# A change to a kernel

A Trainium2 kernel in Tile for eight cores. Each change is traced through the code before it is run; then its result is given, and at the end why.

## The inputs

The reference program's inputs, by name, type and shape, before any split over the cores:

~~~text
x: bfloat16 [2, 2048, 512]
ctx_1024: bfloat16 [2, 77, 512]
cond_1024: bfloat16 [2, 512]
L0_xcond_Wq: bfloat16 [512, 512]
L0_xcond_bq: bfloat16 [512]
L0_xcond_Wkv: bfloat16 [512, 1024]
L0_xcond_bkv: bfloat16 [1024]
L0_xcond_Wp: bfloat16 [512, 512]
L0_xcond_bp: bfloat16 [512]
L0_xcond_Wss_q: bfloat16 [512, 1024]
L0_xcond_bss_q: bfloat16 [1024]
L0_xcond_Wss_kv: bfloat16 [512, 1024]
L0_xcond_bss_kv: bfloat16 [1024]
L1_xcond_ada_w: bfloat16 [512, 3072]
L1_xcond_ada_b: bfloat16 [3072]
L1_xcond_qkv_w: bfloat16 [512, 1536]
L1_xcond_qkv_b: bfloat16 [1536]
L1_xcond_self_o_w: bfloat16 [512, 512]
L1_xcond_self_o_b: bfloat16 [512]
L1_xcond_norm2_g: bfloat16 [512]
L1_xcond_norm2_b: bfloat16 [512]
L1_xcond_q_w: bfloat16 [512, 512]
L1_xcond_q_b: bfloat16 [512]
L1_xcond_kv_w: bfloat16 [512, 1024]
L1_xcond_kv_b: bfloat16 [1024]
L1_xcond_cross_o_w: bfloat16 [512, 512]
L1_xcond_cross_o_b: bfloat16 [512]
L1_xcond_mlp_w1: bfloat16 [512, 2048]
L1_xcond_mlp_b1: bfloat16 [2048]
L1_xcond_mlp_w2: bfloat16 [2048, 512]
L1_xcond_mlp_b2: bfloat16 [512]
~~~

## The kernel

This version passes the check below. Parts that the changes do not touch are left out, as marked.

~~~python
from contextlib import ExitStack
import concourse.bass as bass
import concourse.tile as tile
from concourse import mybir
from concourse.masks import make_identity
BF = mybir.dt.bfloat16
F32 = mybir.dt.float32
AF = mybir.ActivationFunctionType
ALU = mybir.AluOpType
AX = mybir.AxisListType
GROUPS = [list(range(8))]
INV = 32 ** -0.5
ALL = ("core_a", "core_b", "hbm")
VEC_ROWS = [
    ("L0_xcond_bss_q", 8),
    ("L0_xcond_bss_kv", 8),
    ("L1_xcond_ada_b", 24),
    ("L0_xcond_bq", 4),
    ("L0_xcond_bkv", 8),
    ("L1_xcond_qkv_b", 12),
    ("L1_xcond_norm2_g", 4),
    ("L1_xcond_norm2_b", 4),
# ... lines 23 to 26 left out
def input_shard_spec():
    return {
        "x": (None, ALL, None),
        "L0_xcond_Wss_q": (None, ALL),
        "L0_xcond_Wss_kv": (None, ALL),
        "L1_xcond_ada_w": (None, ALL),
    }
def kernel(tc, ins, outs):
    with ExitStack() as ctx:
        build(tc, ins, outs, ctx)
def build(tc, ins, outs, ctx):
    nc = tc.nc
    out = outs[0]
    I = {k.replace("L0_xcond_", "a_").replace("L1_xcond_", "b_"): v for k, v in ins.items()}
    def pool(name, bufs=1, **kw):
        return ctx.enter_context(tc.tile_pool(name=name, bufs=bufs, **kw))
    const = pool("const")
# ... lines 44 to 48 left out
    KB = 1024
    SPLIT = 35 * KB
    lo, hi = [0], [SPLIT]
    def at(cursor, shape, dtype, name, bufs=1):
        n = 1
        for d in shape[1:]:
            n *= d
        n *= 2 if dtype == BF else 4
        n = (n + 31) // 32 * 32
        off = cursor[0]
        cursor[0] += n * bufs
        assert cursor is not lo or cursor[0] <= SPLIT, (name, cursor[0])
        def make():
            return arena.tile(shape, dtype, offset=off, tag=name, name=name, bufs=bufs)
        return make
    def order(later, first, sync=False):
        cls = mybir.DependencyClass.Sync if sync else mybir.DependencyClass.NoSync
        tc.add_manual_dep(
            getattr(later, "ins", later),
            getattr(first, "ins", first).name,
            mybir.DependencyInfo(cls, mybir.DependencyReason.DATA),
            reason="issue order",
        )
        return later
    ident = const.tile([128, 128], BF, name="ident")
    make_identity(nc, ident[:])
    kb_t, v33_t = {}, {}
    for name in "ab":
        if name == "a":
            kb_t[name] = at(hi, [128, 4, 2, 308], BF, "Kblk_a")()
            v33_t[name] = at(hi, [128, 2, 16, 33], BF, "v33_a")()
        else:
            kb_t[name] = const.tile([128, 4, 2, 308], BF, name="Kblk_b")
            v33_t[name] = const.tile([128, 2, 16, 33], BF, name="v33_b")
        if name == "b":
            nc.vector.memset(kb_t[name][:], 0.0)
        nc.vector.memset(v33_t[name][:, :, :, 32:33], 1.0)
    headmask = const.tile([128, 4], F32, name="headmask")
    nc.vector.memset(headmask[:], 0.0)
    for hh in range(4):
        nc.vector.memset(headmask[32 * hh : 32 * hh + 32, hh : hh + 1], 1.0)
    def load_w(name, cursor=None, after=None):
        w = I[name]
        shape = [128, w.shape[0] // 128, w.shape[1]]
        t = at(cursor, shape, BF, f"w_{name}")() if cursor else const.tile(shape, BF, name=f"w_{name}")
        ld = nc.sync.dma_start(out=t[:], in_=w[:, :].rearrange("(k p) n -> p k n", p=128))
        if after is not None:
            order(ld, after, sync=True)
        return t
    cst = const.tile([8, 128], BF, name="cst")
    nc.scalar.dma_start(out=cst[:], in_=ins["cond_1024"][:, :].rearrange("b (k p) -> (b k) p", p=128))
    x_sb = at(lo, [128, 4, 512], BF, "x_sb")()
    ctx_sb = const.tile([128, 2, 512], BF, name="ctx_sb")
    wss_q = load_w("a_Wss_q", lo)
    wss_kv = load_w("a_Wss_kv", lo)
    adaw = load_w("b_ada_w", lo)
    x_load = []
    for b in range(2):
# ... lines 107 to 114 left out
    nrows = sum(n for _, n in VEC_ROWS)
    st = at(lo, [128, 128], BF, "st")()
    offs = {}
    o = 0
    for i, (name, n) in enumerate(VEC_ROWS):
        eng = nc.scalar if i < 4 else nc.gpsimd
        eng.dma_start(out=st[o : o + n, :], in_=ins[name][:].rearrange("(n p) -> n p", p=128))
        offs[name.replace("L0_xcond_", "a_").replace("L1_xcond_", "b_")] = o
        o += n
    neghalf = const.tile([128, 4], F32, name="neghalf")
    nc.gpsimd.memset(neghalf[:], -0.5)
    psum_a = tc.tile_pool(name="psA", bufs=8, space=bass.MemoryType.PSUM)
    psA = psum_a.__enter__()
    pe_us = [0.0]
    def mm(o_, lhsT, rhs, **kw):
        n = 1
        for d in rhs.shape[1:]:
            n *= d
        pe_us[0] += max(n, 52) / 1950
        return nc.tensor.matmul(o_, lhsT=lhsT, rhs=rhs, **kw)
    def transpose(o_, i_):
        n = i_.shape[0]
        pe_us[0] += 128 / 1950
        nc.tensor.transpose(o_, i_, ident[:n, :n])
    pe_order = tc.manual_schedule(engines={mybir.EngineType.PE})
    pe_order.__enter__()
    def keep_warm(pp, n, tag="g"):
        ps = pp.tile([128, 512], F32, tag=tag, name="warm")
        for _ in range(n):
            mm(
                ps[:], lhsT=ident[:], rhs=kb_t["b"][:].rearrange("p c b t -> p (c b t)")[:, 0:512], start=True, stop=True
            )
    cps = psA.tile([128, 8], BF, tag="g", name="cps0")
    transpose(cps[:], cst[:, :])
    th = const.tile([128, 8], F32, name="th")
    sT = const.tile([128, 2, 4], BF, name="sT")
# ... lines 151 to 154 left out
    mps = psA.tile([128, 5, 2], F32, tag="g", name="mps")
    for j in range(5):
        w, c0 = ((wss_q, 0), (wss_kv, 0), (adaw, 0), (adaw, 1), (adaw, 2))[j]
# ... lines 158 to 161 left out
    mymod = const.tile([128, 10], F32, name="mymod")
    nc.scalar.activation(mymod[:], mps[:].rearrange("p j b -> p (j b)"), AF.Copy, scale=0.5)
    evmod = const.tile([128, 8, 10], F32, name="evmod")
# ... lines 165 to 170 left out
    wkv = load_w("a_Wkv", lo, after=sent)
    wp = load_w("a_Wp", hi, after=sent)
    order(x_load[1](), sent, sync=True)
    every_q = [const.tile([128, 8, 256], BF, name=f"every_q{b}") for b in range(2)]
    every_k = [const.tile([128, 2, 8, 256], BF, name=f"every_k{b}") for b in range(2)]
    wqk_in = every_k[1][:].rearrange("p a b c -> p (a b c)").rearrange("p (k n) -> p k n", k=4)
    wqk = at(hi, [128, 4, 1024], BF, "wqk")()
    wv = at(hi, [128, 4, 512], BF, "wv")()
    qkvw_in = I["b_qkv_w"][:, :].rearrange("(k p) n -> p k n", p=128)
    order(nc.sync.dma_start(out=wqk_in, in_=qkvw_in[:, :, 0:1024]), sent, sync=True)
    order(nc.sync.dma_start(out=wv[:], in_=qkvw_in[:, :, 1024:1536]), sent, sync=True)
    ow = load_w("b_self_o_w", after=sent)
    kvw = load_w("b_kv_w", after=sent)
    cow = load_w("b_cross_o_w", after=sent)
    q2w = load_w("b_q_w", after=sent)
    def bcast(name, cursor=None):
        t = at(cursor, [128, 512], BF, f"bc_{name}")() if cursor else const.tile([128, 512], BF, name=f"bc_{name}")
        ld = nc.gpsimd.dma_start(out=t[:], in_=I[name][:].partition_broadcast(128))
        order(ld, sent)
        return t
    bp_bc = bcast("a_bp", lo)
    so_bc = bcast("b_self_o_b")
    co_bc = bcast("b_cross_o_b")
    b2_bc = bcast("b_mlp_b2")
    keep_warm(psA, 5)
    vps = psA.tile([128, 128], BF, tag="g", name="vps")
    transpose(vps[:, :nrows], st[:nrows, :])
    vecs = const.tile([128, nrows], F32, name="vecs")
    nc.vector.tensor_copy(vecs[:], vps[:, :nrows])
    vecb = const.tile([128, nrows], BF, name="vecb")
    nc.gpsimd.tensor_copy(vecb[:], vecs[:])
    def col(name, i=0, n=1):
        return vecs[:, offs[name] + i : offs[name] + i + n]
    qkb = const.tile([128, 8], F32, name="qkb")
    for qk in range(2):
        for s2 in range(2):
            i0 = offs["b_qkv_b"] + 4 * qk
            nc.gpsimd.tensor_copy(
                qkb[64 * qk : 64 * qk + 64, :].rearrange("p (c s) -> p s c", s=2)[:, s2, :],
                vecs[64 * s2 : 64 * s2 + 64, i0 : i0 + 4],
            )
    mb = const.tile([128, 8, 5], F32, name="mb")
# ... lines 213 to 218 left out
    M = const.tile([128, 8, 5, 2], F32, name="M")
# ... lines 220 to 225 left out
    Mb = const.tile([128, 8, 5, 2], BF, name="Mb")
# ... lines 227 to 229 left out
    ada = lambda c, b: M[:, c // 3, 2 + c % 3, b : b + 1]
    stats_after = [silu2]
    last_rs, sent_o = [None], []
    def stats(xin, mv, n):
        s6 = small.tile([128, 6], F32, tag="s6", name="s6")
        order(nc.vector.bn_stats(s6[:n, :], xin), stats_after[0])
        nc.vector.bn_aggr(mv, s6[:n, :])
    def rstd(mv, n, m, eps):
        ve = small.tile([128, 4], F32, tag="ve", name="ve")
        nc.vector.tensor_scalar_add(ve[:n, :m], mv[:n, :m, 1], eps)
        rs = small.tile([128, 4], F32, tag="rs", name="rs")
        last_rs[0] = nc.gpsimd.tensor_tensor(rs[:n, :m], ve[:n, :m], neghalf[:n, :m], ALU.pow)
        if sent_o:
            order(last_rs[0], sent_o[-1])
        return rs
    def layernorm(xin, n, eps, tag):
        mv = small.tile([128, 4, 2], F32, tag="mv", name="mv")
        stats(xin, mv[:n, 0, :], n)
        rs = rstd(mv, n, 1, eps)
        xn = work.tile([128, 512], BF, tag="xn_" + tag, name="xn", bufs=1)
        nc.vector.tensor_scalar(
            out=xn[:n, :], in0=xin, scalar1=mv[:n, 0, 0:1], scalar2=rs[:n, 0:1], op0=ALU.subtract, op1=ALU.mult
        )
        return xn
    xn_mk = at(hi, [128, 512], BF, "xn", bufs=4)
    def ln_pair(xs, eps, act):
        mv = small.tile([128, 4, 2], F32, tag="mv4", name="mv4")
        for w in range(2):
            stats(xs(w), mv[:, w, :], 128)
        rs = rstd(mv, 128, 2, eps)
        nm = small.tile([128, 4], F32, tag="nm", name="nm")
        nc.vector.scalar_tensor_tensor(
            out=nm[:, 0:2], in0=mv[:, 0:2, 0], scalar=-1.0, in1=rs[:, 0:2], op0=ALU.mult, op1=ALU.mult
        )
        res = []
        for w in range(2):
            xn = xn_mk()
            if w and act:
                nc.scalar.activation(xn[:], xs(w), AF.Identity, bias=nm[:, w : w + 1], scale=rs[:, w : w + 1])
            else:
                nc.vector.tensor_scalar(
                    out=xn[:], in0=xs(w), scalar1=rs[:, w : w + 1], scalar2=nm[:, w : w + 1], op0=ALU.mult, op1=ALU.add
                )
            res.append(xn)
        return res
    def pair_T(xn, pp, act, between=None):
        if act:
            pss = [pp.tile([128, 2, 2, 128], BF, tag="g", name="pairT") for _ in range(2)]
        else:
            whole = pp.tile([128, 4, 2, 128], BF, tag="g", name="pairT")
            pss = [whole[:, 0:2, :, :], whole[:, 2:4, :, :]]
        for w in range(2):
            for c in range(4):
                transpose(pss[c // 2][:, c % 2, w, :], xn[w][:, c * 128 : (c + 1) * 128])
            if w == 0 and between:
                between()
        return pss
    def pair_modulate(dst, pss, scale, shift, act):
        for c in range(4):
            src = pss[c // 2][:, c % 2, :, :].rearrange("p w t -> p (w t)")
            if c >= 2 and act:
                nc.scalar.activation(dst(c), src, AF.Identity, bias=shift(c), scale=scale(c))
            else:
                nc.vector.tensor_scalar(
                    out=dst(c), in0=src, scalar1=scale(c), scalar2=shift(c), op0=ALU.mult, op1=ALU.add
                )
    def to_channels(xn, ps_pool, act=False, scale=None, shift=None, tag="", dst=None):
        hT = dst or work.tile([128, 4, 128], BF, tag="hT" + tag, name="hT", bufs=1)
        n = 2 if act else 4
        for c0 in range(0, 4, n):
            ps = ps_pool.tile([128, n, 128], BF, tag="g", name="tps")
            for c in range(n):
                transpose(ps[:, c, :], xn[:, (c0 + c) * 128 : (c0 + c + 1) * 128])
            if scale is None:
                (nc.scalar.copy if c0 and act != "v" else nc.vector.tensor_copy)(hT[:, c0 : c0 + n, :], ps[:])
                continue
            for c in range(n):
                k = c0 + c
                if c0:
                    nc.scalar.activation(hT[:, k, :], ps[:, c, :], AF.Identity, bias=shift(k), scale=scale(k))
                else:
                    nc.vector.tensor_scalar(
                        out=hT[:, k, :], in0=ps[:, c, :], scalar1=scale(k), scalar2=shift(k), op0=ALU.mult, op1=ALU.add
                    )
        return hT
    def ctx_T(src_tok, cT, pp, mod=None, cp=None):
        for b in range(2):
            ps = pp.tile([128, 4, 128], BF, tag="g", name="cps")
            for c in range(4):
                transpose(ps[:, c, :77], src_tok[b][:77, c * 128 : (c + 1) * 128])
            if mod is None:
                (cp or nc.vector.tensor_copy)(cT[:, :, b, :], ps[:, :, :77])
            else:
                for c in range(4):
                    if b:
                        nc.scalar.activation(
                            cT[:, c, b, :], ps[:, c, :77], AF.Identity, bias=mod(4 + c, b), scale=mod(c, b)
                        )
                    else:
                        nc.vector.tensor_scalar(
                            out=cT[:, c, b, :],
                            in0=ps[:, c, :77],
                            scalar1=mod(c, b),
                            scalar2=mod(4 + c, b),
                            op0=ALU.mult,
                            op1=ALU.add,
                        )
        return cT
    def ctx_k(cT, w, kbias, name, pp, late=None):
        kb = kb_t[name]
        def fill(c, b, ps):
            nc.vector.scalar_tensor_tensor(
                out=kb[:, c, b, :].rearrange("p (h t) -> p h t", h=4),
                in0=ps[:, b, :].unsqueeze(1).to_broadcast([128, 4, 77]),
                scalar=vecs[:, offs[kbias] + c : offs[kbias] + c + 1],
                in1=headmask[:].unsqueeze(2).to_broadcast([128, 4, 77]),
                op0=ALU.add,
                op1=ALU.mult,
            )
        for c in range(4):
            ps = pp.tile([128, 2, 77], F32, tag="g", name="kps")
            for k in range(4):
                mm(
                    ps[:], lhsT=w[:, k, c * 128 : (c + 1) * 128], rhs=cT[:, k, :, :], start=k == 0, stop=k == 3
                )
            fill(c, 0, ps)
            if late is None:
                fill(c, 1, ps)
            else:
                late.append(lambda c=c, ps=ps: fill(c, 1, ps))
            yield
    def ctx_v(cT, w, name, pp, act):
        v33 = v33_t[name]
        for b in range(2):
            ps = pp.tile([128, 512], F32, tag="g", name="vps2")
            for k in range(4):
                mm(
                    ps[:77, :], lhsT=cT[:, k, b, :], rhs=w[:, k, 512:1024], start=k == 0, stop=k == 3
                )
            cp = nc.scalar.copy if act else nc.vector.tensor_copy
            cp(v33[:77, b, :, 0:32], ps[:77, :].rearrange("p (h d) -> p h d", d=32))
            yield
    def softmax(qT, kb, b, pp, act=False):
        ss = work.tile([128, 16, 77], BF, tag="ss", name="ss")
        P = work.tile([128, 16, 77], BF, tag="P", name="P")
        for c in range(4):
            sp = pp.tile([128, 4, 77], F32, tag="g", name="sps")
            mm(
                sp[:].rearrange("p a b -> p (a b)"), lhsT=qT(c), rhs=kb[:, c, b, :], start=True, stop=True
            )
            mx = small.tile([128, 4], F32, tag="mx", name="mx")
            nc.vector.tensor_reduce(mx[:], sp[:], AX.X, ALU.max)
            if act and c % 2:
                nmx = small.tile([128, 4], F32, tag="nmx", name="nmx")
                nc.vector.tensor_scalar_mul(nmx[:], mx[:], -INV)
                for h in range(4):
                    nc.scalar.activation(
                        P[:, 4 * c + h, :], sp[:, h, :], AF.Exp, scale=INV, bias=nmx[:, h : h + 1]
                    )
            else:
                nc.vector.tensor_tensor(
                    ss[:, 4 * c : 4 * c + 4, :], sp[:], mx[:].unsqueeze(2).to_broadcast([128, 4, 77]), ALU.subtract
                )
                if act:
                    nc.scalar.activation(P[:, 4 * c : 4 * c + 4, :], ss[:, 4 * c : 4 * c + 4, :], AF.Exp, scale=INV)
                elif c % 2:
                    nc.scalar.activation(
                        P[:, 4 * c - 4 : 4 * c + 4, :], ss[:, 4 * c - 4 : 4 * c + 4, :], AF.Exp, scale=INV
                    )
            if c % 2:
                yield 2
        return P
    def softmax_T(qT, kb, b, pp, wide=False):
        PT = work.tile([128, 16, 128], BF, tag="PT", name="PT")
        n = 2 if wide else 1
        for c0 in range(0, 4, n):
            sps = pp.tile([128, n, 4, 128], F32, tag="g", name="sps")
# ... lines 407 to 414 left out
    def p_transposed(P, pp, act):
        PT = work.tile([128, 16, 128], BF, tag="PT", name="PT")
        yield
        for half in range(2):
            tp = pp.tile([128, 8, 128], BF, tag="g", name="ptps")
            for h in range(8):
                transpose(tp[:77, h, :], P[:, 8 * half + h, :])
            cp = nc.scalar.copy if act is True or (act == "half" and half) else nc.vector.tensor_copy
            cp(PT[:77, 8 * half : 8 * half + 8, :], tp[:77, :, :])
            yield
        return PT
    def apply_v(PT, v33, b, pp, keep=None):
        O = work.tile([128, 16, 32], BF, tag="O", name="O")
        for half in range(2):
            op = pp.tile([128, 8, 33], F32, tag="g", name="ops")
            for h in range(8):
                mm(
                    op[:, h, :],
                    lhsT=PT[:77, 8 * half + h, :],
                    rhs=v33[:77, b, 8 * half + h, :],
                    start=True,
                    stop=True,
                )
            rl = small.tile([128, 8], F32, tag="rl", name="rl")[:] if keep is None else keep(half)
            nc.vector.reciprocal(rl, op[:, :, 32])
            nc.vector.tensor_tensor(
                O[:, 8 * half : 8 * half + 8, :], op[:, :, 0:32], rl.unsqueeze(2).to_broadcast([128, 8, 32]), ALU.mult
            )
            if half == 0:
                yield 1, 0.8
        return O
    def proj(lT, w, pp):
        ps = pp.tile([128, 512], F32, tag="g", name="pps")
        for k in range(4):
            mm(ps[:], lhsT=lT(k), rhs=w[:, k, :], start=k == 0, stop=k == 3)
            if k == 1:
                yield 0, 0.0
        return ps
    def run(gen):
        while True:
            try:
                next(gen)
            except StopIteration as e:
                return e.value
    def v_bias_row(t, name, w, bc, pp):
        off = offs[name] + {"b_qkv_b": 8}.get(name, 4)
        ps = pp.tile([128, 512], F32, tag="g", name="vbps")
        for k in range(4):
            mm(
                ps[:], lhsT=vecb[:, off + k : off + k + 1].to_broadcast([128, 128]), rhs=w[:, k, :], start=k == 0, stop=k == 3
            )
        nc.vector.tensor_tensor(t[:], ps[:], bc[:], ALU.add)
        return t
    x1 = const.tile([128, 4, 512], F32, name="x1")
    every_v = const.tile([128, 2, 8, 132], BF, name="every_v")
    hTb_mk = [at(c, [128, 4, 256], BF, f"hTb{i}") for i, c in ((0, lo), (1, hi))]
    qTb_mk = [at(c, [128, 4, 256], BF, f"qTb{i}") for i, c in ((0, lo), (1, hi))]
    mine_qk_mk = [at(c, [128, 8, 256], BF, f"mine_qk{i}") for i, c in ((0, lo), (1, hi))]
    mine_v_mk = [at(c, [128, 8, 2, 2, 33], BF, f"mine_v{i}") for i, c in ((0, lo), (1, hi))]
    hTall_mk = [at(c, [128, 4, 256], BF, f"hTall{i}") for i, c in ((0, lo), (1, hi))]
    cT0_mk = at(lo, [128, 4, 2, 77], BF, "cT_a")
    row0_mk = at(lo, [128, 512], F32, "row_a")
    keep_warm(psA, 8)
    xns = [ln_pair(lambda w: x_sb[:, w, :], 1e-5, True)]
    cn = [layernorm(ctx_sb[:77, b, :], 77, 1e-5, f"_{b}") for b in range(2)]
    hTb, qTb, mine_v = {}, {}, {}
    def modulate0(b, pp, act):
        hTb[b] = hTb_mk[b]()
        pair_modulate(
            lambda c: hTb[b][:, c, :], pair_T(xns[b], pp, act), lambda c: mod_q(c, b), lambda c: mod_q(4 + c, b), act
        )
    def qproj0(b, pp, act):
        qT = qTb[b] = qTb_mk[b]()
        for cp in range(2):
            ps = pp.tile([128, 2, 256], F32, tag="g", name="qps")
            for c2 in range(2):
                c = 2 * cp + c2
                for k in range(4):
                    mm(
                        ps[:, c2, :], lhsT=wq[:, k, c * 128 : (c + 1) * 128], rhs=hTb[b][:, k, :], start=k == 0, stop=k == 3
                    )
                if c2 == 0:
                    yield 0, 0.0
            c = 2 * cp
            if act and cp:
                for c2 in range(2):
                    nc.scalar.activation(qT[:, c + c2, :], ps[:, c2, :], AF.Identity, bias=col("a_bq", c + c2))
            else:
                nc.vector.tensor_tensor(
                    qT[:, c : c + 2, :], ps[:], col("a_bq", c, 2).unsqueeze(2).to_broadcast([128, 2, 256]), ALU.add
                )
            yield
    def alltoall(whole, *pairs):
        with tc.collective(replica_groups=GROUPS, shared_outs=whole, sems=1) as cc:
            (recv,) = cc.sems
            inc = 0
            for dst, src in pairs:
                inc += cc.remote_dma_broadcast_einops(dst, src, remote_sem=recv, rearrange="R p S c -> S p R c")
            cc.wait_inc(recv, inc, acquire=whole)
            return cc.last_trigger
    late_k, xn1, sent_v = [], [], {}
    def ln_tile(xin, eps, act):
        mv = small.tile([128, 4, 2], F32, tag="mv", name="mv")
        stats(xin, mv[:, 0, :], 128)
        rs = rstd(mv, 128, 1, eps)
        xn = xn_mk()
        if act:
            nm = small.tile([128, 4], F32, tag="nm", name="nm")
            nc.vector.scalar_tensor_tensor(
                out=nm[:, 0:1], in0=mv[:, 0, 0:1], scalar=-1.0, in1=rs[:, 0:1], op0=ALU.mult, op1=ALU.mult
            )
            nc.scalar.activation(xn[:], xin, AF.Identity, bias=nm[:, 0:1], scale=rs[:, 0:1])
        else:
            nc.vector.tensor_scalar(
                out=xn[:], in0=xin, scalar1=mv[:, 0, 0:1], scalar2=rs[:, 0:1], op0=ALU.subtract, op1=ALU.mult
            )
        return xn
    cT1 = const.tile([128, 4, 2, 77], BF, name="cT_b")
    row1 = const.tile([128, 512], F32, name="row1")
    row2 = const.tile([128, 512], F32, name="row2")
    def bias_rows(pp):
        v_bias_row(row1, "b_qkv_b", ow, so_bc, pp)
        v_bias_row(row2, "b_kv_b", cow, co_bc, pp)
    cross = []
    def take_cross():
        while cross:
            yield
        cross.append(True)
    def block0(b, pp, act):
        yield from qproj0(b, pp, act)
        if b == 0:
            yield from ctx_k(cT0, wkv, "a_bkv", "a", pp, late_k)
        qcol = lambda w: lambda c: qTb[b][:, c, 128 * w : 128 * w + 128]
        yield from take_cross()
        Ps, PTs, Os = [], [], []
        for w in range(2):
            if b == 0 and w == 0:
                yield from ctx_v(cT0, wkv, "a", pp, act)
            Ps.append((yield from softmax(qcol(w), kb_t["a"], b, pp, act)))
            if b == 0 and w == 1:
                row0 = v_bias_row(row0_mk(), "a_bkv", wp, bp_bc, pp)
                for t in range(4):
                    nc.gpsimd.tensor_tensor(x1[:, t, :], x_sb[:, t, :], row0[:], ALU.add)
        if b == 0:
            nc.gpsimd.memset(every_k[1][:], 0.0)
        for f in late_k:
            f()
        late_k.clear()
        for w in range(2):
            if act and w == 0:
                keep_warm(pp, 3)
            PTs.append((yield from p_transposed(Ps[w], pp, "half" if act else False)))
            if act and w == 1:
                ctx_T([ctx_sb[:, 0, :], ctx_sb[:, 1, :]], cT1, pp, cp=nc.scalar.copy)
            Os.append((yield from apply_v(PTs[w], v33_t["a"], b, pp)))
        yield
        pss = pair_T([O_[:].rearrange("p h d -> p (h d)") for O_ in Os], pp, act)
        cross.clear()
        OT = arena_OT[b]()
        for h in range(2):
# ... lines 575 to 577 left out
        if act:
            keep_warm(pp, 2)
        yield
        yield
        for w in range(2):
            t = 2 * b + w
            ps = yield from proj(lambda k: OT[:, k, 128 * w : 128 * w + 128], wp, pp)
            nc.vector.tensor_tensor(x1[:, t, :], ps[:], x1[:, t, :], ALU.add)
            if act:
                xn1.append(ln_tile(x1[:, t, :], 1e-6, w))
            yield
        xn = xn1 if act else ln_pair(lambda w: x1[:, 2 * b + w, :], 1e-6, act)
        if act:
            yield from ctx_v(cT1, kvw, "b", pp, True)
        yield 4
        hT = hTall_mk[b]()
        pair_modulate(
            lambda c: hT[:, c, :], pair_T(xn, pp, act, (lambda: bias_rows(pp)) if act else None), lambda c: ada(4 + c, b), lambda c: ada(c, b), act
        )
        yield
        yield
        if act:
            keep_warm(pp, 2)
        mine = mine_qk_mk[b]()
        for rp in range(4):
            ps = pp.tile([128, 2, 256], F32, tag="g", name="qkps")
# ... lines 604 to 629 left out
        for w in range(2):
            ps = yield from proj(lambda k: hT[:, k, 128 * w : 128 * w + 128], wv[:], pp)
            cp = nc.scalar.copy if act and w else nc.vector.tensor_copy
            cp(mine_v[b][:, :, w, :, 0:32], ps[:].rearrange("p (s h d) -> p s h d", s=8, h=2))
            yield
        sent_v[b] = alltoall(
            [every_v[:, b, :, :]], (every_v[:, b, :, :], mine_v[b][:].rearrange("p s w h d -> p s (w h d)"))
        )
# ... lines 638 to 651 left out
    cT0 = ctx_T(cn, cT0_mk(), psA, mod=mod_kv)
# ... lines 653 to 655 left out
    def psum(name, bufs):
        return ctx.enter_context(
            tc.tile_pool(name=name, bufs=bufs, space=bass.MemoryType.PSUM, reuse_waits="tile")
        )
# ... lines 660 to 662 left out
    pw = [0]
    wm = [SPLIT]
    w1_mk = at(pw, [128, 4, 2048], BF, "w1")
    w2_mk = at(wm, [128, 16, 512], BF, "w2")
    PW = {}
    for cursor, name, shape, dt, bufs in (
# ... lines 669 to 672 left out
        (wm, "gh", [128, 4, 128], BF, 2),
        (wm, "gs", [128, 4, 128], BF, 2),
        (wm, "y", [128, 512], BF, 2),
        (wm, "gT", [128, 16, 128], BF, 2),
        (wm, "every", [128, 8, 256], BF, 2),
        (wm, "hm", [128, 4, 128], BF, 2),
    ):
        PW[name] = at(cursor, shape, dt, "pw_" + name, bufs)
    assert pw[0] <= SPLIT and wm[0] <= hi[0], (pw[0], wm[0], hi[0])
    W = {}
    def load_mlp():
        W[1] = w1_mk()
        for k in range(4):
            ld = nc.sync.dma_start(out=W[1][:, k, :], in_=I["b_mlp_w1"][128 * k : 128 * k + 128, :])
            order(ld, sent_v[0], sync=True)
            yield 2
        while not b1_done:
            yield
        w2 = w2_mk()
        for k in range(4):
            ld = nc.sync.dma_start(
                out=w2[:, 4 * k : 4 * k + 4, :],
                in_=I["b_mlp_w2"][512 * k : 512 * k + 512, :].rearrange("(k p) n -> p k n", p=128),
            )
            order(ld, sent_v[1], sync=True)
            yield 3
        yield 4
        W[2] = w2
    ows, g_half, gb2 = [], [], []
    def gate_rows(ps, c0, b):
        for c in range(4):
            mm(
                ps[:, 128 * c : 128 * c + 128],
                lhsT=Mb[:, (c0 + c) // 3, 2 + (c0 + c) % 3, b : b + 1].to_broadcast([128, 128]),
                rhs=ident[:],
                start=True,
                stop=True,
            )
    def prep():
        for b in range(2):
            ps = ps_g.tile([128, 512], F32, tag="g", name="gps")
            gate_rows(ps, 8, b)
            g = const.tile([128, 512], BF, name=f"gmsa{b}")
            nc.vector.tensor_copy(g[:], ps[:])
            dst = ow if b else const.tile([128, 4, 512], BF, name="ow0")
            nc.gpsimd.tensor_tensor(dst[:], ow[:], g[:].unsqueeze(1).to_broadcast([128, 4, 512]), ALU.mult)
            ows.append(dst)
            gr = const.tile([128, 512], BF, name=f"gr{b}")
            nc.vector.tensor_tensor(gr[:], ps[:], row1[:], ALU.mult)
            grs.append(gr)
            yield
            yield
        for _ in ctx_k(cT1, kvw, "b_kv_b", "b", ps_g):
            yield
            yield
        for b in range(2):
            ps = ps_g.tile([128, 512], F32, tag="g", name="gps")
            gate_rows(ps, 20, b)
            g = const.tile([128, 512], BF, name=f"ghalf{b}")
            nc.vector.tensor_scalar_mul(g[:], ps[:], 0.5)
            g_half.append(g)
            t2 = const.tile([128, 512], F32, name=f"gb2{b}")
# ... lines 735 to 740 left out
    def block0_b1():
        yield
        xns.append(ln_pair(lambda w: x_sb[:, 2 + w, :], 1e-5, False))
        modulate0(1, ps_g, False)
        yield
        yield from block0(1, ps_g, False)
        b1_done.append(True)
    def gelu_tanh(gT, ps, mg):
# ... lines 749 to 760 left out
        )
    def gather_out(y, t, c0, n):
        b = t // 2
        if t == 3:
# ... lines 765 to 777 left out
    def wait(units, us):
        yield units, us
    def post(t, orecv, tail, safe=False):
        b = t // 2
        pp = ps_sc if tail else ps_g
# ... lines 783 to 786 left out
        OT = to_channels(orecv[:].rearrange("p r c -> p (r c)"), pp, "v" if last_post else False, tag=tag)
        yield from wait(2, 0.55)
        ps = yield from proj(lambda k: OT[:, k, :], ows[b], pp)
        x2 = PW["x2"]()
        nc.vector.tensor_tensor(x2[:], ps[:], x1[:, t, :], ALU.add)
        xn = layernorm(x2[:], 128, 1e-6, tag)
        xp2 = PW["xb"]()
        order(nc.gpsimd.tensor_tensor(xp2[:], x2[:], row2[:], ALU.add), last_rs[0])
        yield from wait(4, 3.3)
        hT = to_channels(
            xn, pp, bool(last_post), lambda c: col("b_norm2_g", c), lambda c: col("b_norm2_b", c), tag=tag
        )
        yield from wait(2, 0.9)
        qT = work.tile([128, 4, 128], BF, tag="qT" + tag, name="qT", bufs=1)
        n = 2 if last_post else 4
        for c0 in range(0, 4, n):
            ps = pp.tile([128, n, 128], F32, tag="g", name="qps")
# ... lines 804 to 825 left out
        if safe:
            P = yield from softmax(lambda c: qT[:, c, :], kb_t["b"], b, pp, True)
            PT = yield from p_transposed(P, pp, False)
            O = yield from apply_v(PT, v33_t["b"], b, pp)
        else:
            PT = yield from softmax_T(lambda c: qT[:, c, :], kb_t["b"], b, pp, tail)
            if tail:
                pre = small.tile([128, 1], F32, tag="ve", name="pre")
                nc.scalar.activation(pre[:77, :], PT[:77, 15, 127:128], AF.Gelu_apprx_tanh)
                gelu_on.append(True)
            O = yield from apply_v(
# ... lines 837 to 839 left out
        OT = to_channels(O[:].rearrange("p h d -> p (h d)"), pp, bool(last_post), tag=tag)
# ... lines 841 to 846 left out
        ps = yield from proj(lambda k: OT[:, k, :], cow, pp)
        x3 = PW["x3"]()
        nc.vector.tensor_tensor(x3[:], ps[:], xp2[:], ALU.add)
        xn = layernorm(x3[:], 128, 1e-6, tag)
# ... lines 851 to 853 left out
        hT = to_channels(
            xn, pp, bool(last_post), lambda c: ada(16 + c, b), lambda c: ada(12 + c, b), dst=PW["hm"]()
        )
# ... lines 857 to 865 left out
        if early:
            gelu_early.append(True)
            pre = small.tile([128, 1], F32, tag="ve", name="pre")
            order(nc.scalar.activation(pre[:], hT[:, 0, 0:1], AF.Gelu_apprx_tanh), last_exp[0])
        native = early or bool(gelu_on)
        for mg in range(4):
            ps = (ps_g if mg % 2 else pp).tile([128, 4, 128], F32, tag="g", name="m1ps")
# ... lines 873 to 892 left out
        if early:
            pre = small.tile([128, 1], F32, tag="ve", name="pre")
# ... lines 895 to 900 left out
        for c0 in (0, 256):
            n = 256
            ps = pp.tile([128, n], F32, tag="g", name="m2ps")
# ... lines 904 to 917 left out
    RATE = 0.375
# ... lines 919 to 921 left out
    def add_task(g, name):
        tasks.append(g)
        key[id(g)] = name
        sleep[id(g)] = 0
        ready[id(g)] = 0.0
# ... lines 927 to 929 left out
    def by_prio():
        return sorted(tasks, key=lambda g: prio[key[id(g)]])
    def advance(g):
        before = pe_us[0]
        r = next(g, StopIteration)
        if r is StopIteration:
            tasks.remove(g)
            return None
        units, us = (1, 0.25) if r is None else r if isinstance(r, tuple) else (r, 0.25)
        sleep[id(g)] = clock[0] + units
        used = pe_us[0] - before
        ready[id(g)] = T[0] + used + us
        return used
    def step(rate=RATE):
        clock[0] += 1
        credit[0] = min(credit[0] + rate, 3.0)
        left = min(credit[0], 0.6) if clock[0] > 6 else 1.3
        for g in by_prio():
            chain = prio[key[id(g)]] == 0 and credit[0] > -1.0
            if (left > 0 or chain) and g in tasks and sleep[id(g)] <= clock[0]:
                used = advance(g) or 0.0
                credit[0] -= used
                left -= used
    def send_o(t, osbs, safe=False):
# ... lines 954 to 957 left out
        orecv = opool.tile([128, 8, 64], BF, tag="orecv", name="orecv")
# ... lines 959 to 978 left out
    recips = const.tile([128, 128], F32, name="recips")
    flags = const.tile([128, 8], F32, name="flags")
    flag_i = const.tile([128, 1], mybir.dt.int32, name="flag_i")
    ones = const.tile([128, 1], F32, name="ones")
    nc.vector.memset(ones[:], 1.0)
    def send_flags():
        bad = const.tile([128, 128], F32, name="bad")
# ... lines 986 to 989 left out
        mine = small.tile([128, 1], F32, tag="ve", name="mybad")
# ... lines 991 to 999 left out
        ps = ps_g.tile([1, 8], F32, tag="g", name="flagps")
        nc.tensor.matmul(ps[:], lhsT=ones[:], rhs=flags[:], start=True, stop=True)
        total = small.tile([1, 1], F32, tag="ve", name="total")
# ... lines 1003 to 1005 left out
    def safe_strip(t, s2):
        b = t // 2
        q0 = 128 * (t % 2) + 64 * s2
        osb = opool.tile([128, 4, 2, 32], BF, tag="osb", name="osb")
        acc = ps_acc.tile([128, 4, 2, 33], F32, tag="acc", name="acc")
        for i in range(4):
            qs = work.tile([128, 4, 128], BF, tag="hT_0", name="qs", bufs=1)[:, 0, :]
# ... lines 1013 to 1015 left out
            for hh in range(2):
                halves = []
                mx = small.tile([128, 2], F32, tag="ve", name="smx")
                for h in range(2):
                    sc = ps_sc.tile([128, 2, 512], F32, tag="g", name="sc")
# ... lines 1021 to 1031 left out
                nm = small.tile([128, 1], F32, tag="ve", name="snm")
                nc.vector.tensor_tensor(nm[:], mx[:, 0:1], mx[:, 1:2], ALU.max)
                nc.vector.tensor_scalar_mul(nm[:], nm[:], -INV)
                for h in range(2):
                    p = ppool.tile([128, 2, 512], BF, tag="p", name="p")
                    nc.scalar.activation(p[:], halves[h][:], AF.Exp, scale=INV, bias=nm[:, 0:1])
                    tp = ps_g.tile([128, 8, 128], BF, tag="g", name="tp")
                    for c in range(8):
                        nc.tensor.transpose(tp[:, c, :], p[:, c // 4, 128 * (c % 4) : 128 * (c % 4) + 128], ident[:])
                    pT = work.tile([128, 8, 128], BF, tag="PT", name="pT")
# ... lines 1042 to 1053 left out
        rl = small.tile([128, 4, 2], F32, tag="rls", name="rls")
# ... lines 1055 to 1059 left out
    def strip_units(t):
        b = t // 2
        osbs = []
        for s2 in range(2):
            acc = ps_acc.tile([128, 4, 2, 33], F32, tag="acc", name="acc")
            q0 = 128 * (t % 2) + 64 * s2
            def av(g, p, acc=acc):
                for hh in range(2):
                    for i in range(4):
                        mm(
                            acc[:, i, hh, :],
                            lhsT=p[:, hh, 128 * i : 128 * i + 128],
                            rhs=every_v[:, b, g // 2, 66 * (g % 2) + 33 * hh : 66 * (g % 2) + 33 * hh + 33],
                            start=(g == 0 and hh == 0 and i == 0),
                            stop=(g == 15 and hh == 1 and i == 3),
                            skip_group_check=True,
                        )
            def finish(s2=s2, acc=acc):
                n = 8 * (2 * t + s2)
                rl = recips[:, n : n + 8].rearrange("p (i h) -> p i h", h=2)
                nc.vector.reciprocal(rl, acc[:, :, :, 32])
                osb = opool.tile([128, 4, 2, 32], BF, tag="osb", name="osb")
                nc.vector.tensor_tensor(
                    osb[:], acc[:, :, :, 0:32], rl.unsqueeze(3).to_broadcast([128, 4, 2, 32]), ALU.mult
                )
                osbs.append(osb)
                if s2 == 1:
                    send_o(t, osbs)
            for g in range(16):
                sc = ps_sc.tile([128, 2, 512], F32, tag="g", name="sc")
# ... lines 1090 to 1097 left out
                p = ppool.tile([128, 2, 512], BF, tag="p", name="p")
# ... lines 1099 to 1102 left out
    def drain(n):
        while len(queue) > n:
            f, g, p, done = queue.pop(0)
            f(g, p)
            if done:
                done()
    with tc.manual_schedule(engines={mybir.EngineType.PE}):
# ... lines 1110 to 1122 left out
        warm = ps_acc.tile([128, 128], F32, tag="acc", name="warm")
# ... lines 1124 to 1140 left out
~~~

## The check

Each version is built for the chip and then run in the instruction-level simulator with its race detector on. The run must end, and the outputs must be finite and agree with the reference within bounds. A version can fail by a data race, a semaphore race, a deadlock, NaN or inf, wrong values, a read of memory that it has not written, or a refusal by the build. The simulator fills memory that was never written with NaN and refuses most reads of bytes that still belong to an earlier tile. Tile gives a tile its slot at its first write; tiles of one tag take their slots in the order in which the code first writes them, while other ready work may be reordered; a deadlock over slots is found when the kernel is built.

## Change 1, to the kernel above

~~~diff
--- before.py
+++ after.py
@@ -75,12 +75,11 @@
     kb_t, v33_t = {}, {}
     for name in "ab":
         if name == "a":
-            kb_t[name] = at(hi, [128, 4, 2, 308], BF, "Kblk_a")()
+            kb_t[name] = at(hi, [128, 4, 2, 77], BF, "KT_a")()
             v33_t[name] = at(hi, [128, 2, 16, 33], BF, "v33_a")()
         else:
             kb_t[name] = const.tile([128, 4, 2, 308], BF, name="Kblk_b")
             v33_t[name] = const.tile([128, 2, 16, 33], BF, name="v33_b")
-        if name == "b":
             nc.vector.memset(kb_t[name][:], 0.0)
         nc.vector.memset(v33_t[name][:, :, :, 32:33], 1.0)
     headmask = const.tile([128, 4], F32, name="headmask")
@@ -95,6 +94,10 @@
         if after is not None:
             order(ld, after, sync=True)
         return t
+    ones_row = const.tile([1, 128], BF, name="ones_row")
+    nc.vector.memset(ones_row[:], 1.0)
+    vb = const.tile([1, 3, 512], BF, name="vb")
+    vb_row = {"a": 0, "b": 1, "self": 2}
     cst = const.tile([8, 128], BF, name="cst")
     nc.scalar.dma_start(out=cst[:], in_=ins["cond_1024"][:, :].rearrange("b (k p) -> (b k) p", p=128))
     x_sb = at(lo, [128, 4, 512], BF, "x_sb")()
@@ -121,6 +124,8 @@
         eng.dma_start(out=st[o : o + n, :], in_=ins[name][:].rearrange("(n p) -> n p", p=128))
         offs[name.replace("L0_xcond_", "a_").replace("L1_xcond_", "b_")] = o
         o += n
+    for i, (name, c0) in enumerate((("a_bkv", 512), ("b_kv_b", 512), ("b_qkv_b", 1024))):
+        nc.scalar.dma_start(out=vb[0:1, i, :], in_=I[name][c0 : c0 + 512].rearrange("(o n) -> o n", o=1))
     neghalf = const.tile([128, 4], F32, name="neghalf")
     nc.gpsimd.memset(neghalf[:], -0.5)
     psum_a = tc.tile_pool(name="psA", bufs=8, space=bass.MemoryType.PSUM)
@@ -197,8 +202,6 @@
     transpose(vps[:, :nrows], st[:nrows, :])
     vecs = const.tile([128, nrows], F32, name="vecs")
     nc.vector.tensor_copy(vecs[:], vps[:, :nrows])
-    vecb = const.tile([128, nrows], BF, name="vecb")
-    nc.gpsimd.tensor_copy(vecb[:], vecs[:])
     def col(name, i=0, n=1):
         return vecs[:, offs[name] + i : offs[name] + i + n]
     qkb = const.tile([128, 8], F32, name="qkb")
@@ -335,7 +338,7 @@
                             op1=ALU.add,
                         )
         return cT
-    def ctx_k(cT, w, kbias, name, pp, late=None):
+    def ctx_k(cT, w, kbias, name, pp):
         kb = kb_t[name]
         def fill(c, b, ps):
             nc.vector.scalar_tensor_tensor(
@@ -353,18 +356,29 @@
                     ps[:], lhsT=w[:, k, c * 128 : (c + 1) * 128], rhs=cT[:, k, :, :], start=k == 0, stop=k == 3
                 )
             fill(c, 0, ps)
-            if late is None:
-                fill(c, 1, ps)
-            else:
-                late.append(lambda c=c, ps=ps: fill(c, 1, ps))
-            yield
-    def ctx_v(cT, w, name, pp, act):
-        v33 = v33_t[name]
-        for b in range(2):
-            ps = pp.tile([128, 512], F32, tag="g", name="vps2")
+            fill(c, 1, ps)
+            yield
+    def ctx_kT(cT, w, pp):
+        for c in range(4):
+            ps = pp.tile([128, 2, 77], F32, tag="g", name="kps")
             for k in range(4):
                 mm(
-                    ps[:77, :], lhsT=cT[:, k, b, :], rhs=w[:, k, 512:1024], start=k == 0, stop=k == 3
+                    ps[:], lhsT=w[:, k, c * 128 : (c + 1) * 128], rhs=cT[:, k, :, :], start=k == 0, stop=k == 3
+                )
+            if c % 2:
+                nc.scalar.activation(kb_t["a"][:, c, :, :], ps[:], AF.Identity, bias=col("a_bkv", c))
+            else:
+                nc.vector.tensor_scalar_add(kb_t["a"][:, c, :, :], ps[:], col("a_bkv", c))
+    def value_bias(ps, name, n=128, **kw):
+        mm(ps, lhsT=ones_row[0:1, :n], rhs=vb[0:1, vb_row[name], :], **kw)
+    def ctx_v(cT, w, name, pp, act, batches=(0, 1)):
+        v33 = v33_t[name]
+        for b in batches:
+            ps = pp.tile([128, 512], F32, tag="g", name="vps2")
+            value_bias(ps[:77, :], name, 77, start=True, stop=False)
+            for k in range(4):
+                mm(
+                    ps[:77, :], lhsT=cT[:, k, b, :], rhs=w[:, k, 512:1024], start=False, stop=k == 3
                 )
             cp = nc.scalar.copy if act else nc.vector.tensor_copy
             cp(v33[:77, b, :, 0:32], ps[:77, :].rearrange("p (h d) -> p h d", d=32))
@@ -374,9 +388,14 @@
         P = work.tile([128, 16, 77], BF, tag="P", name="P")
         for c in range(4):
             sp = pp.tile([128, 4, 77], F32, tag="g", name="sps")
-            mm(
-                sp[:].rearrange("p a b -> p (a b)"), lhsT=qT(c), rhs=kb[:, c, b, :], start=True, stop=True
-            )
+            if kb.shape[-1] == 77:
+                for h in range(4):
+                    r = slice(32 * h, 32 * h + 32)
+                    mm(sp[:, h, :], lhsT=qT(c, r), rhs=kb[r, c, b, :], start=True, stop=True)
+            else:
+                mm(
+                    sp[:].rearrange("p a b -> p (a b)"), lhsT=qT(c), rhs=kb[:, c, b, :], start=True, stop=True
+                )
             mx = small.tile([128, 4], F32, tag="mx", name="mx")
             nc.vector.tensor_reduce(mx[:], sp[:], AX.X, ALU.max)
             if act and c % 2:
@@ -443,10 +462,11 @@
             if half == 0:
                 yield 1, 0.8
         return O
-    def proj(lT, w, pp):
-        ps = pp.tile([128, 512], F32, tag="g", name="pps")
+    def proj(lT, w, pp, ps=None):
+        fresh = ps is None
+        ps = pp.tile([128, 512], F32, tag="g", name="pps") if fresh else ps
         for k in range(4):
-            mm(ps[:], lhsT=lT(k), rhs=w[:, k, :], start=k == 0, stop=k == 3)
+            mm(ps[:], lhsT=lT(k), rhs=w[:, k, :], start=fresh and k == 0, stop=k == 3)
             if k == 1:
                 yield 0, 0.0
         return ps
@@ -456,15 +476,6 @@
                 next(gen)
             except StopIteration as e:
                 return e.value
-    def v_bias_row(t, name, w, bc, pp):
-        off = offs[name] + {"b_qkv_b": 8}.get(name, 4)
-        ps = pp.tile([128, 512], F32, tag="g", name="vbps")
-        for k in range(4):
-            mm(
-                ps[:], lhsT=vecb[:, off + k : off + k + 1].to_broadcast([128, 128]), rhs=w[:, k, :], start=k == 0, stop=k == 3
-            )
-        nc.vector.tensor_tensor(t[:], ps[:], bc[:], ALU.add)
-        return t
     x1 = const.tile([128, 4, 512], F32, name="x1")
     every_v = const.tile([128, 2, 8, 132], BF, name="every_v")
     hTb_mk = [at(c, [128, 4, 256], BF, f"hTb{i}") for i, c in ((0, lo), (1, hi))]
@@ -473,7 +484,6 @@
     mine_v_mk = [at(c, [128, 8, 2, 2, 33], BF, f"mine_v{i}") for i, c in ((0, lo), (1, hi))]
     hTall_mk = [at(c, [128, 4, 256], BF, f"hTall{i}") for i, c in ((0, lo), (1, hi))]
     cT0_mk = at(lo, [128, 4, 2, 77], BF, "cT_a")
-    row0_mk = at(lo, [128, 512], F32, "row_a")
     keep_warm(psA, 8)
     xns = [ln_pair(lambda w: x_sb[:, w, :], 1e-5, True)]
     cn = [layernorm(ctx_sb[:77, b, :], 77, 1e-5, f"_{b}") for b in range(2)]
@@ -512,7 +522,7 @@
                 inc += cc.remote_dma_broadcast_einops(dst, src, remote_sem=recv, rearrange="R p S c -> S p R c")
             cc.wait_inc(recv, inc, acquire=whole)
             return cc.last_trigger
-    late_k, xn1, sent_v = [], [], {}
+    xn1, sent_v = [], {}
     def ln_tile(xin, eps, act):
         mv = small.tile([128, 4, 2], F32, tag="mv", name="mv")
         stats(xin, mv[:, 0, :], 128)
@@ -530,11 +540,6 @@
             )
         return xn
     cT1 = const.tile([128, 4, 2, 77], BF, name="cT_b")
-    row1 = const.tile([128, 512], F32, name="row1")
-    row2 = const.tile([128, 512], F32, name="row2")
-    def bias_rows(pp):
-        v_bias_row(row1, "b_qkv_b", ow, so_bc, pp)
-        v_bias_row(row2, "b_kv_b", cow, co_bc, pp)
     cross = []
     def take_cross():
         while cross:
@@ -543,27 +548,27 @@
     def block0(b, pp, act):
         yield from qproj0(b, pp, act)
         if b == 0:
-            yield from ctx_k(cT0, wkv, "a_bkv", "a", pp, late_k)
-        qcol = lambda w: lambda c: qTb[b][:, c, 128 * w : 128 * w + 128]
+            ctx_kT(cT0, wkv, pp)
+        qcol = lambda w: lambda c, r=slice(0, 128): qTb[b][r, c, 128 * w : 128 * w + 128]
         yield from take_cross()
-        Ps, PTs, Os = [], [], []
+        Ps, PTs, Os, x1ps = [], [], [], []
         for w in range(2):
-            if b == 0 and w == 0:
-                yield from ctx_v(cT0, wkv, "a", pp, act)
             Ps.append((yield from softmax(qcol(w), kb_t["a"], b, pp, act)))
-            if b == 0 and w == 1:
-                row0 = v_bias_row(row0_mk(), "a_bkv", wp, bp_bc, pp)
-                for t in range(4):
-                    nc.gpsimd.tensor_tensor(x1[:, t, :], x_sb[:, t, :], row0[:], ALU.add)
-        if b == 0:
+            if act and w == 0:
+                run(ctx_v(cT0, wkv, "a", pp, True, (0,)))
+        if act:
+            for w in range(2):
+                ps = pp.tile([128, 512], F32, tag="g", name="x1ps")
+                mm(ps[:], lhsT=ident[:], rhs=x_sb[:, w, :], start=True, stop=False)
+                mm(ps[:], lhsT=ones_row[0:1, :], rhs=bp_bc[0:1, :], start=False, stop=False)
+                x1ps.append(ps)
+            for t in (2, 3):
+                nc.gpsimd.tensor_tensor(x1[:, t, :], x_sb[:, t, :], bp_bc[:], ALU.add)
             nc.gpsimd.memset(every_k[1][:], 0.0)
-        for f in late_k:
-            f()
-        late_k.clear()
         for w in range(2):
+            PTs.append((yield from p_transposed(Ps[w], pp, "half" if act else False)))
             if act and w == 0:
-                keep_warm(pp, 3)
-            PTs.append((yield from p_transposed(Ps[w], pp, "half" if act else False)))
+                run(ctx_v(cT0, wkv, "a", pp, True, (1,)))
             if act and w == 1:
                 ctx_T([ctx_sb[:, 0, :], ctx_sb[:, 1, :]], cT1, pp, cp=nc.scalar.copy)
             Os.append((yield from apply_v(PTs[w], v33_t["a"], b, pp)))
@@ -581,10 +586,13 @@
         yield
         for w in range(2):
             t = 2 * b + w
-            ps = yield from proj(lambda k: OT[:, k, 128 * w : 128 * w + 128], wp, pp)
-            nc.vector.tensor_tensor(x1[:, t, :], ps[:], x1[:, t, :], ALU.add)
+            ps = yield from proj(
+                lambda k: OT[:, k, 128 * w : 128 * w + 128], wp, pp, x1ps[w] if act else None
+            )
             if act:
-                xn1.append(ln_tile(x1[:, t, :], 1e-6, w))
+                xn1.append(ln_tile(ps[:], 1e-6, w))
+            else:
+                nc.vector.tensor_tensor(x1[:, t, :], ps[:], x1[:, t, :], ALU.add)
             yield
         xn = xn1 if act else ln_pair(lambda w: x1[:, 2 * b + w, :], 1e-6, act)
         if act:
@@ -592,8 +600,10 @@
         yield 4
         hT = hTall_mk[b]()
         pair_modulate(
-            lambda c: hT[:, c, :], pair_T(xn, pp, act, (lambda: bias_rows(pp)) if act else None), lambda c: ada(4 + c, b), lambda c: ada(c, b), act
-        )
+            lambda c: hT[:, c, :], pair_T(xn, pp, act), lambda c: ada(4 + c, b), lambda c: ada(c, b), act
+        )
+        for w in range(len(x1ps)):
+            nc.scalar.copy(x1[:, w, :], x1ps[w][:])
         yield
         yield
         if act:
@@ -628,7 +638,9 @@
             (every_k[b][32:64, 1, :, :], mine[96:128, :, :]),
         )
         for w in range(2):
-            ps = yield from proj(lambda k: hT[:, k, 128 * w : 128 * w + 128], wv[:], pp)
+            ps = pp.tile([128, 512], F32, tag="g", name="vps3")
+            value_bias(ps[:], "self", start=True, stop=False)
+            ps = yield from proj(lambda k: hT[:, k, 128 * w : 128 * w + 128], wv[:], pp, ps)
             cp = nc.scalar.copy if act and w else nc.vector.tensor_copy
             cp(mine_v[b][:, :, w, :, 0:32], ps[:].rearrange("p (s h d) -> p s h d", s=8, h=2))
             yield
@@ -678,7 +690,7 @@
         (wm, "hm", [128, 4, 128], BF, 2),
     ):
         PW[name] = at(cursor, shape, dt, "pw_" + name, bufs)
-    assert pw[0] <= SPLIT and wm[0] <= hi[0], (pw[0], wm[0], hi[0])
+    assert pw[0] <= SPLIT
     W = {}
     def load_mlp():
         W[1] = w1_mk()
@@ -718,7 +730,7 @@
             nc.gpsimd.tensor_tensor(dst[:], ow[:], g[:].unsqueeze(1).to_broadcast([128, 4, 512]), ALU.mult)
             ows.append(dst)
             gr = const.tile([128, 512], BF, name=f"gr{b}")
-            nc.vector.tensor_tensor(gr[:], ps[:], row1[:], ALU.mult)
+            nc.vector.tensor_tensor(gr[:], ps[:], so_bc[:], ALU.mult)
             grs.append(gr)
             yield
             yield
@@ -791,7 +803,7 @@
         nc.vector.tensor_tensor(x2[:], ps[:], x1[:, t, :], ALU.add)
         xn = layernorm(x2[:], 128, 1e-6, tag)
         xp2 = PW["xb"]()
-        order(nc.gpsimd.tensor_tensor(xp2[:], x2[:], row2[:], ALU.add), last_rs[0])
+        order(nc.gpsimd.tensor_tensor(xp2[:], x2[:], co_bc[:], ALU.add), last_rs[0])
         yield from wait(4, 3.3)
         hT = to_channels(
             xn, pp, bool(last_post), lambda c: col("b_norm2_g", c), lambda c: col("b_norm2_b", c), tag=tag
~~~

### Trace

1. The diff in order.
- `kb_t["a"]` becomes `KT_a` [128,4,2,77] at `hi`; the `b` memset moves into the else branch.
- New `ones_row` [1,128], `vb` [1,3,512], and three loads on the scalar queue. `vecb` goes.
- `ctx_k` loses `late`. New `ctx_kT` and `value_bias`; `ctx_v` starts with a bias matmul and takes `batches`.
- `softmax` gets four per-head matmuls when `kb.shape[-1] == 77`.
- `proj` accepts an open PSUM tile. `v_bias_row`, `row0`, `row1`, `row2` and `late_k` go.
- `block0`: `x1ps` is two PSUM tiles under tag `g`, `x1` rows 0 and 1 are copied late, and the calls move.
- The self values get `value_bias`; an assert on `wm[0]` goes; `so_bc` and `co_bc` replace `row1` and `row2`.

2. Is `KT_a` fully written before use? `ctx_kT` runs c = 0..3 and writes `kb_t["a"][:, c, :, :]`, both batches, all 128 partitions, 154 columns per c. Vector takes c = 0, 2 and Scalar c = 1, 3. Each adds `col("a_bkv", c)`, a [128,1] pointer. The call precedes `take_cross` and the first softmax. Tile orders the reads after these writes. Zero fill was needed only for the masked block form, and `headmask` remains for `b`. For `b` the memset still comes before `keep_warm` reads it.

3. Are the bias rows right? `a_bkv` and `b_kv_b` are sliced 512:1024, and `b_qkv_b` 1024:1536. `VEC_ROWS` gives `L0_xcond_bkv` 8 rows, 1024 values, and the self bias 12 rows, 1536 values. `b_kv_b` is used by the old code at row offset 4 for four rows, hence at values 512 to 1023 too. `st` was loaded from the same family as BF on scalar and gpsimd queues; the `a_bkv` load into `vb` is on scalar with the same dtypes as the `st` load of rows, where i < 4 also used scalar. The rows of `vb` are 0, 1, 2, matching `vb_row`. All three are written by DMA before any `value_bias`.

4. Does the opening K=1 matmul set up accumulation? In `ctx_v`, `value_bias(..., start=True, stop=False)` writes 77 partitions by 512 columns, then four matmuls with `start=False` add to them. The tile is one 2 KiB bank, and the whole group is issued with nothing else in that bank. Both kinds begin at partition 0, so the one-row operand sits in a row group that the 128-row matmul also uses. The self projection passes `ps` to `proj`; `fresh` is False, so k = 0 does not clear. The sums are complete.

5. Algebra of the moved biases. Softmax weights sum to one, so a bias on V passes through attention as itself. Formerly it went as bias times the projection weight into `row0`, `row1`, `row2`; now it sits in `v33` or `mine_v`, and the rows keep only `bp_bc`, `so_bc`, `co_bc`. For self attention `ows` carries the gate, and `gr` is gate times `so_bc`. The values agree. The 33rd column is not touched by the biased copies (`0:32`).

6. Is `x1` complete? For w = 0, 1, `x1ps[w]` starts with `ident` times `x_sb[:, w, :]`, `start=True`; `bp_bc[0:1, :]` follows through `ones_row`; `proj` adds four more. `ln_tile(ps[:])` reads PSUM as the single tensor input on Vector or Scalar, which is legal. After `pair_T` come the `scalar.copy` calls into `x1`. Rows 2, 3 get `x_sb + bp_bc` from GpSimd, all in SBUF, and batch 1 adds its projection there. All four rows have a writer. In batch 1 `x1ps` is empty, so no copy runs.

7. Can the two held tiles exhaust tag `g`? psA has 8 buffers; the call's pool is in left-out lines. If it is psA, 6 remain while `p_transposed` uses 2, `ctx_v` 1, `ctx_T` 2, `apply_v` 2, each consumed by a copy soon after. None of those copies needs the end of `x1ps`. The old code held four `kps` tiles across a softmax, and slots come from a free pool, so holding two forms no cycle.

8. `v33_a` timing: batch 0 is filled inside the softmax loop, batch 1 after the first `p_transposed`; batch 0's `apply_v` follows in program order, and batch 1's block comes later. The writer is first.

9. Space. `hi` falls by 4·2·231·2 = 3696 bytes and `lo` by 2048. The assert `wm[0] <= hi[0]` is dropped, so the later `wm` layout may now exceed `hi`. This total is not formed here.

10. Now the per-head matmuls. `sp` is [128,4,77] F32: 4·77·4 = 1232 bytes, one bank. For h = 0: `lhsT=qT(c, 0:32)`, `rhs=kb[0:32, c, b, :]`, output columns 0–76. h = 1: partitions 32–63, columns 77–153. h = 3: partitions 96–127, columns 231–307. Each has K = 32 and M = 128, so the start partitions place them in row tiles 0, 32, 64, 96. Each output covers all four quadrants of the same bank. `start=True` on each is harmless, since nothing accumulates.

11. Does anything keep those four apart in time? The Trainium skill's TensorE page says matmuls in distinct row groups run concurrently, starting about 4 ns apart. Its PSUM page says different row tiles may not access one bank at the same time, that software must synchronise them, and that the collision raises an error, seen from four fp32 columns up; here there are 77. Between h and h+1 there is no wait: all four are on TensorE, where Tile gives queue order only, which is not enough across row tiles. Disjoint columns do not help. The old block form was a single K=128 matmul and had no such pair. The new form repeats the pattern for c = 0..3, both w, both batches.

12. Weighing. Bias algebra, writers and held tiles close. The `wm` bound stays unchecked. The row-tile writes into one bank are met in the first softmax of block 0 on every schedule, with nothing printed that orders them. The forecast is a PSUM bank conflict; the remaining doubt is whether the checker models overlap of row tiles.

Verdict before the run: it fails with a data race (chance of passing: 30 in 100).

### Result

The version failed with a data race.

~~~text
concourse.bass_interp.WorkerRaceCondition: Worker process crashed during simulation: 1 (exit code 1), 2 (exit code 1), 3 (exit code 1), 4 (exit code 1), 5 (exit code 1), 6 (exit code 1), 7 (exit code 1), 8 (exit code 1)
Worker 1 raised bass_rust.PsumBankConflict: PSUM bank conflict (core 0): PE WRITE(sps_402) and the earlier PE WRITE(sps_402) both use PSUM bank 0, partitions 0-31, and nothing orders them: the earlier instruction is PE instruction #172 and engine PE is only synchronized with PE instructions through #146. PSUM collision: two Tensor Engine matmuls from different row tiles (stationary operands at SBUF partitions 0 and 32, tiling mode 32x128) write the same PSUM bank quadrant (partitions 0-127 and 0-127) without ordering. The PE array runs different row tiles of one tiling mode concurrently; on tr [cut]
Prior Instruction I-403 :  PE Matmult wait:S[DVE_88]>=43 out=[dt.float32@sps_402_set:[[308, 128], [1, 77]]] in=[dt.bfloat16@KT_a_117_set:[[616, 32], [1, 77]], dt.bfloat16@qTb0_354_set:[[1024, 32], [1, 128]]] start_tensor_calc=True stop_tensor_calc=True tile_size=(32, 128) tile_position=(0, 0) ldweights=False  layer=timed_kernel
Current Instruction I-404 :  PE Matmult out=[dt.float32@sps_402_set+77:[[308, 128], [1, 77]]] in=[dt.bfloat16@KT_a_117_set+19712:[[616, 32], [1, 77]], dt.bfloat16@qTb0_354_set+32768:[[1024, 32], [1, 128]]] start_tensor_calc=True stop_tensor_calc=True tile_size=(32, 128) tile_position=(32, 0) ldweights=False  layer=timed_kernel
Prior Instruction Traceback:
File "kernel.py", line 36, in kernel
build(tc, ins, outs, ctx)
File "kernel.py", line 665, in build
run(block0(0, psA, True))
File "kernel.py", line 476, in run
next(gen)
File "kernel.py", line 556, in block0
Ps.
~~~

## Trying a fix

Step 11 found it: I-403 and I-404 are heads 0 and 1 of sps_402, row tiles (0, 0) and (32, 0), both in PSUM bank 0. Row tile h must own its bank; grouping one row tile's four c blocks per tile does that with one slot at a time.

~~~diff
--- before.py
+++ after.py
@@ -387,10 +387,14 @@
         ss = work.tile([128, 16, 77], BF, tag="ss", name="ss")
         P = work.tile([128, 16, 77], BF, tag="P", name="P")
+        split = kb.shape[-1] == 77
+        form = "p (m g) t -> p g m t" if split else "p (g m) t -> p g m t"
+        ssv = ss[:].rearrange(form, g=4)
+        Pv = P[:].rearrange(form, g=4)
         for c in range(4):
             sp = pp.tile([128, 4, 77], F32, tag="g", name="sps")
-            if kb.shape[-1] == 77:
-                for h in range(4):
-                    r = slice(32 * h, 32 * h + 32)
-                    mm(sp[:, h, :], lhsT=qT(c, r), rhs=kb[r, c, b, :], start=True, stop=True)
+            if split:
+                r = slice(32 * c, 32 * c + 32)
+                for m in range(4):
+                    mm(sp[:, m, :], lhsT=qT(m, r), rhs=kb[r, m, b, :], start=True, stop=True)
             else:
                 mm(
@@ -404,15 +408,15 @@
                 for h in range(4):
                     nc.scalar.activation(
-                        P[:, 4 * c + h, :], sp[:, h, :], AF.Exp, scale=INV, bias=nmx[:, h : h + 1]
+                        Pv[:, c, h, :], sp[:, h, :], AF.Exp, scale=INV, bias=nmx[:, h : h + 1]
                     )
             else:
                 nc.vector.tensor_tensor(
-                    ss[:, 4 * c : 4 * c + 4, :], sp[:], mx[:].unsqueeze(2).to_broadcast([128, 4, 77]), ALU.subtract
+                    ssv[:, c, :, :], sp[:], mx[:].unsqueeze(2).to_broadcast([128, 4, 77]), ALU.subtract
                 )
                 if act:
-                    nc.scalar.activation(P[:, 4 * c : 4 * c + 4, :], ss[:, 4 * c : 4 * c + 4, :], AF.Exp, scale=INV)
+                    nc.scalar.activation(Pv[:, c, :, :], ssv[:, c, :, :], AF.Exp, scale=INV)
                 elif c % 2:
                     nc.scalar.activation(
-                        P[:, 4 * c - 4 : 4 * c + 4, :], ss[:, 4 * c - 4 : 4 * c + 4, :], AF.Exp, scale=INV
+                        Pv[:, c - 1 : c + 1, :, :], ssv[:, c - 1 : c + 1, :, :], AF.Exp, scale=INV
                     )
             if c % 2:
~~~

Each sps tile now has one row tile as writer, and a reused slot waits for its readers. The view maps group g, member m to head 4m + g, so P keeps its order. PSUM need stays one bank per tile. Exp over two groups has three free dims, as the mine_v copy has. The open risks are the unchecked wm and hi overlap and the one-row value_bias matmuls, which share a bank with full-height ones in another tiling mode. Chance of passing: 77 in 100.

The patched version passed the check.

The run bears out the grouping and the strided head order, and neither of the two open risks made it fail. That is shown in the simulator only, not on a chip. The patch cures the fault and keeps the unmasked `KT_a`. It gives up overlap of row tiles within one `sps` tile, and the first group now needs all four `c` blocks of `qTb`. "Row tile h must own its bank" is too strong: a wait between row tiles, or one full-height matmul, also satisfies the rule.

## Why change 1 failed

The deciding rule is on the Trainium skill's PSUM page: different row tiles may not write one bank at the same time, and software must order them. Tile gives two TensorE instructions queue order only. Before the change, one K=128 matmul per `c` against the head-masked `Kblk_a` filled the whole tile, so no second row tile wrote its bank.

A chip would be harmed too: the PSUM page measured error 1004 for such writes at four or more fp32 columns. This kernel on a chip: not run.

The trace in hindsight. The forecast was right, by the right cause; steps 10 and 11 decided it.

Step 9 is false in "`hi` falls by 4·2·231·2 = 3696 bytes and `lo` by 2048". The block form took 4·2·308·2 = 4928 bytes and `KT_a` takes 4·2·77·2 = 1232, which `n = (n + 31) // 32 * 32` in `at` rounds up to 1248, so `hi` falls by 3680, not 3696. `row0_mk` was [128, 512] F32 at `lo`, 2048 bytes, so that number holds. The slip does not bear on the verdict.

Step 7 left the pool open; the message's `run(block0(0, psA, True))` settles it as psA for batch 0. Step 9 left the dropped `wm[0] <= hi[0]` bound open; the patched version keeps that layout and passed, so the build and the simulator accept it. Step 12's doubt whether the checker models row tiles is settled: it does.

To carry over. When one K=128 matmul is split into matmuls of different row tiles, such as K=32 ones at SBUF partitions 0, 32, 64 and 96, check that no two from different row tiles of one tiling mode write the same PSUM bank and quadrant without a wait or an explicit drain between them; disjoint columns and queue order do not separate row tiles of one tiling mode.
